# Feed-forward layernorm and hi rounding moved from Vector to Scalar, moments split in two, prep schedule shifted, score and maxima matmuls interleaved

A Trainium2 kernel in raw Bass, reviewed for correctness before it was run.

## The reference

~~~python
import numpy as np
import jax
import jax.numpy as jnp
def _softmax(x, axis=-1):
    return jax.nn.softmax(x, axis=axis)
def _gelu(x):
    return jax.nn.gelu(x, approximate=True)
def _silu(x):
    return jax.nn.silu(x)
def _sigmoid(x):
    return jax.nn.sigmoid(x)
def _layernorm(x, axis=-1, eps=1e-05):
    m = jnp.mean(x, axis=axis, keepdims=True)
    v = jnp.var(x, axis=axis, keepdims=True)
    return (x - m) / jnp.sqrt(v + eps)
def _scatter_add(tgt, idx, src, axis=0):
    return tgt.at[idx].add(src)
def _segment_sum(src, seg, n):
    return jax.ops.segment_sum(src, seg, n)
kernel_name = 'mk_macaron_d1_jaxref_r8_190ac3'
def setup_inputs(seed: int=0):
    np.random.seed(seed)
    _w = jnp.asarray
    def _L0_attn_setup():
        import jax, jax.numpy as jnp
        import numpy as np
        B, S, H, NH = (1, 512, 128, 16)
        DH = H // NH
        def _split_heads(x):
            b, s, h = x.shape
            return jnp.transpose(x.reshape(b, s, NH, DH), (0, 2, 1, 3))
        key = jax.random.key(seed)
        ks = jax.random.split(key, 9)
        sc = 0.02
        return {'queries': jax.random.normal(ks[0], (B, S, H), jnp.float32), 'keys': jax.random.normal(ks[1], (B, S, H), jnp.float32), 'values': jax.random.normal(ks[2], (B, S, H), jnp.float32), 'Wq_w': jax.random.normal(ks[3], (H, H), jnp.float32) * sc, 'Wq_b': jax.random.normal(ks[4], (H,), jnp.float32) * sc, 'Wk_w': jax.random.normal(ks[5], (H, H), jnp.float32) * sc, 'Wk_b': jax.random.normal(ks[6], (H,), jnp.float32) * sc, 'Wv_w': jax.random.normal(ks[7], (H, H), jnp.float32) * sc, 'Wv_b': jax.random.normal(ks[8], (H,), jnp.float32) * sc}
    _L0_attn_in = _L0_attn_setup()
    def _L0_ffn_setup():
        import jax, jax.numpy as jnp
        import numpy as np
        EPS = 1e-05
        LN_EPS = 1e-05
        NUM_EXPERTS = 8
        TOP_K = 2
        HIDDEN = 128
        INTER = 256
        def _swiglu(x, wg, wu, wd):
            return jax.nn.silu(x @ wg) * (x @ wu) @ wd
        key = jax.random.key(seed)
        ks = jax.random.split(key, 10)
        B, S, H, I, E = (8, 512, HIDDEN, INTER, NUM_EXPERTS)
        std_h = 1.0 / np.sqrt(H)
        std_i = 1.0 / np.sqrt(I)
        return {'x': jax.random.normal(ks[0], (B, S, H), dtype=jnp.float32), 'ln_scale': jnp.ones((H,), dtype=jnp.float32), 'ln_bias': jnp.zeros((H,), dtype=jnp.float32), 'gate_w': jax.random.normal(ks[1], (E, H), dtype=jnp.float32) * 0.01, 'Wg': jax.random.normal(ks[2], (E, H, I), dtype=jnp.float32) * std_h, 'Wu': jax.random.normal(ks[3], (E, H, I), dtype=jnp.float32) * std_h, 'Wd': jax.random.normal(ks[4], (E, I, H), dtype=jnp.float32) * std_i, 'sWg': jax.random.normal(ks[5], (H, I), dtype=jnp.float32) * std_h, 'sWu': jax.random.normal(ks[6], (H, I), dtype=jnp.float32) * std_h, 'sWd': jax.random.normal(ks[7], (I, H), dtype=jnp.float32) * std_i}
    _L0_ffn_in = _L0_ffn_setup()
    _d = {'L0_attn_queries': _L0_attn_in['queries'], 'L0_attn_keys': _L0_attn_in['keys'], 'L0_attn_values': _L0_attn_in['values'], 'L0_attn_Wq_w': _L0_attn_in['Wq_w'], 'L0_attn_Wq_b': _L0_attn_in['Wq_b'], 'L0_attn_Wk_w': _L0_attn_in['Wk_w'], 'L0_attn_Wk_b': _L0_attn_in['Wk_b'], 'L0_attn_Wv_w': _L0_attn_in['Wv_w'], 'L0_attn_Wv_b': _L0_attn_in['Wv_b'], 'L0_ffn_ln_scale': _L0_ffn_in['ln_scale'], 'L0_ffn_ln_bias': _L0_ffn_in['ln_bias'], 'L0_ffn_gate_w': _L0_ffn_in['gate_w'], 'L0_ffn_Wg': _L0_ffn_in['Wg'], 'L0_ffn_Wu': _L0_ffn_in['Wu'], 'L0_ffn_Wd': _L0_ffn_in['Wd'], 'L0_ffn_sWg': _L0_ffn_in['sWg'], 'L0_ffn_sWu': _L0_ffn_in['sWu'], 'L0_ffn_sWd': _L0_ffn_in['sWd']}
    _x0 = _d['L0_attn_queries']
    _d['L0_attn_queries'] = jax.random.normal(jax.random.fold_in(jax.random.key(seed), 1), (16, 256, 128), dtype=_x0.dtype)
    del _x0
    return _d
def reference(L0_attn_queries, L0_attn_keys, L0_attn_values, L0_attn_Wq_w, L0_attn_Wq_b, L0_attn_Wk_w, L0_attn_Wk_b, L0_attn_Wv_w, L0_attn_Wv_b, L0_ffn_ln_scale, L0_ffn_ln_bias, L0_ffn_gate_w, L0_ffn_Wg, L0_ffn_Wu, L0_ffn_Wd, L0_ffn_sWg, L0_ffn_sWu, L0_ffn_sWd):
    def _L0_attn_ref(queries, keys, values, Wq_w, Wq_b, Wk_w, Wk_b, Wv_w, Wv_b):
        import jax, jax.numpy as jnp
        import numpy as np
        B, S, H, NH = (1, 512, 128, 16)
        DH = H // NH
        def _split_heads(x):
            b, s, h = x.shape
            return jnp.transpose(x.reshape(b, s, NH, DH), (0, 2, 1, 3))
        q = jax.nn.relu(queries @ Wq_w.T + Wq_b)
        k = jax.nn.relu(keys @ Wk_w.T + Wk_b)
        v = jax.nn.relu(values @ Wv_w.T + Wv_b)
        qh, kh, vh = (_split_heads(q), _split_heads(k), _split_heads(v))
        score = jnp.einsum('bhsd,bhtd->bhst', qh, kh) / jnp.sqrt(jnp.float32(DH))
        attn = jax.nn.softmax(score, axis=-1)
        a = jnp.einsum('bhst,bhtd->bhsd', attn, vh)
        a = jnp.transpose(a, (0, 1, 3, 2)).reshape(q.shape[0], q.shape[1], q.shape[2])
        return a + queries
    def _L0_ffn_ref(x, ln_scale, ln_bias, gate_w, Wg, Wu, Wd, sWg, sWu, sWd):
        import jax, jax.numpy as jnp
        import numpy as np
        EPS = 1e-05
        LN_EPS = 1e-05
        NUM_EXPERTS = 8
        TOP_K = 2
        HIDDEN = 128
        INTER = 256
        def _swiglu(x, wg, wu, wd):
            return jax.nn.silu(x @ wg) * (x @ wu) @ wd
        B, S, H = x.shape
        xf = x.reshape(-1, H)
        mu = jnp.mean(xf, axis=-1, keepdims=True)
        var = jnp.var(xf, axis=-1, keepdims=True)
        xn = (xf - mu) * jax.lax.rsqrt(var + LN_EPS) * ln_scale + ln_bias
        logits = xn @ gate_w.T
        probs = jax.nn.softmax(logits, axis=-1)
        tk_probs, tk_idx = jax.lax.top_k(probs, TOP_K)
        tk_probs = tk_probs / (jnp.sum(tk_probs, axis=-1, keepdims=True) + EPS)
        onehot = tk_idx[..., None] == jnp.arange(NUM_EXPERTS)[None, None, :]
        w = jnp.sum(tk_probs[..., None] * onehot.astype(tk_probs.dtype), axis=1)
        out = _swiglu(xf, sWg, sWu, sWd)
        for e in range(NUM_EXPERTS):
            out = out + w[:, e:e + 1] * _swiglu(xf, Wg[e], Wu[e], Wd[e])
        return out.reshape(B, S, H)
    x = L0_attn_queries
    x = x + 0.5 * _L0_ffn_ref(_layernorm(x, axis=-1), L0_ffn_ln_scale, L0_ffn_ln_bias, L0_ffn_gate_w, L0_ffn_Wg, L0_ffn_Wu, L0_ffn_Wd, L0_ffn_sWg, L0_ffn_sWu, L0_ffn_sWd)
    x = x + _L0_attn_ref(_layernorm(x, axis=-1), L0_attn_keys, L0_attn_values, L0_attn_Wq_w, L0_attn_Wq_b, L0_attn_Wk_w, L0_attn_Wk_b, L0_attn_Wv_w, L0_attn_Wv_b)
    x = x + 0.5 * _L0_ffn_ref(_layernorm(x, axis=-1), L0_ffn_ln_scale, L0_ffn_ln_bias, L0_ffn_gate_w, L0_ffn_Wg, L0_ffn_Wu, L0_ffn_Wd, L0_ffn_sWg, L0_ffn_sWu, L0_ffn_sWd)
    return x
_drawn_inputs = setup_inputs
def setup_inputs(seed=0):
    import zlib
    import numpy as np
    out = dict(_drawn_inputs(seed))
    spreads = {'L0_ffn_ln_scale': (1.0, 0.2), 'L0_ffn_ln_bias': (0.0, 0.1)}
    factors = {'L0_attn_keys': 8.0,
     'L0_attn_values': 8.0,
     'L0_attn_Wq_w': 8.0,
     'L0_attn_Wq_b': 8.0,
     'L0_attn_Wk_w': 8.0,
     'L0_attn_Wk_b': 45.811,
     'L0_attn_Wv_w': 8.0,
     'L0_attn_Wv_b': 40.284}
    for name, (base, spread) in spreads.items():
        noise = np.random.default_rng([zlib.crc32(name.encode()), seed]).standard_normal(out[name].shape)
        drawn = base * np.exp(spread * noise) if base else spread * noise
        out[name] = jnp.asarray(drawn.astype(out[name].dtype))
    for name, factor in factors.items():
        out[name] = (out[name] * factor).astype(out[name].dtype)
    return out
~~~

## The kernel before

This version passed the check below.

Parts that the change does not touch are left out, as marked.

~~~python
from contextlib import ExitStack
import numpy as np
import concourse.bass as bass
from concourse import mybir
F32 = mybir.dt.float32
F32R = mybir.dt.float32r
ALU = mybir.AluOpType
ACT = mybir.ActivationFunctionType
AX = mybir.AxisListType
P = 128
NB, S, H = 16, 256, 128
KEYS, NH, DH = 512, 16, 8
NE, TOPK, INTER = 8, 2, 256
LN_EPS, TOPK_EPS = 1e-5, 1e-5
GT = 4
GTOK = GT * P
NG = NB * S // GTOK
EXP = NE + 1
STEPS = 2 * EXP
KB = KEYS // P
HI, HJ = 4, 4
WCOLS = 2 * INTER + 2 * H
LAG = 3
PRE = 6
RAW = 3
QROWS = 96
LN_VAR = 7
RT, RT_SILU = 27, 7
RING_KINDS = ("S", "PROJ", "YT", "MT")
IN_C, IN_K = 7 * 16, 8 * 16
POOL_SETS = 8
PLACED = 16 * 8
RECIPS = 6
def build(nc, d):
    with ExitStack() as ctx:
        def sb(name, shape, dt=F32):
            return ctx.enter_context(nc.sbuf_tensor(name, shape, dt))
        def sem(name):
            return ctx.enter_context(nc.semaphore(name))
        psum = ctx.enter_context(nc.psum_tensor("psum", [P, 8, 512], F32))
# ... lines 41 to 47 left out
        mean = sb("mean", [P, GT])
        mean2 = sb("mean2", [P, GT])
        stats = sb("stats", [P, GT, 6])
        ln_tmp = sb("ln_tmp", [P, 5, GT])
        var_eps = sb("var_eps", [P, GT])
        rstd = sb("rstd", [P, GT])
        rstd2 = sb("rstd2", [P, GT])
        z = sb("z", [P, GT, H])
        zT = sb("zT", [P, GTOK])
        staging = sb("staging", [P, RAW * WCOLS])
        w_raw = staging[:].rearrange("p (r c) -> p r c", r=RAW)
        zT_hi = sb("zT_hi", [P, 2, GTOK], F32R)
        zT_lo = sb("zT_lo", [P, 2, GTOK], F32R)
# ... lines 61 to 109 left out
        gates_scaled, ones_set, pool_set, sel_set = sem("gates_scaled"), sem("ones_set"), sem("pool_set"), sem("sel_set")
        w_rounded, w_split = sem("w_rounded"), sem("w_split")
        k_projected, v_projected, gates_summed = sem("k_projected"), sem("v_projected"), sem("gates_summed")
        k_ready, k_rounded, k_split, k_stacked = sem("k_ready"), sem("k_rounded"), sem("k_split"), sem("k_stacked")
        wq_rounded, wq_split, v_ready, v_padded, sums_read = (sem("wq_rounded"), sem("wq_split"), sem("v_ready"),
                                                              sem("v_padded"), sem("sums_read"))
        ln_stat, ln_var, ln_rstd, ln_done = sem("ln_stat"), sem("ln_var"), sem("ln_rstd"), sem("ln_done")
        ln_stat2, ln_var2, ln_rstd2 = sem("ln_stat2"), sem("ln_var2"), sem("ln_rstd2")
        z_turned, z_copied, z_rounded, z_split = sem("z_turned"), sem("z_copied"), sem("z_rounded"), sem("z_split")
        logits_ready, rt_step, rt_silu = sem("logits_ready"), sem("rt_step"), sem("rt_silu")
        route_turned, route_copied = sem("route_turned"), sem("route_copied")
        gate_ready, up_ready, bc_ready, down_done = sem("gate_ready"), sem("up_ready"), sem("bc_ready"), sem("down_done")
        silu_ready, up_used, h_ready = sem("silu_ready"), sem("up_used"), sem("h_ready")
# ... lines 123 to 133 left out
        G_BANK, U_BANK, BC_BANK, OUT_BANK, Z_BANK, R_BANK = (0, 1), (2, 3), 4, 5, 6, 7
        S_BANK, A_BANK, B_BANK, M_BANK = (0, 2), 4, 5, (6, 7)
        KP_BANK, VP_BANK, GS_BANK = (0, 1, 2, 3), 4, 5
        def bank(b, rows=P):
            return psum[0:rows, b, :]
        def of_group(buf, g):
            return buf[:, bass.ds(g, 1), :].rearrange("p a n -> p (a n)")
        block = ctx.enter_context(nc.Block())
        def ffn_windows(eng, window):
            window(0, 0, PRE, False)
            with eng.Fori(0, NG - 1) as g:
                window(g, PRE, PRE + STEPS, False)
            window(NG - 1, PRE, STEPS, True)
        def group_step(g, k):
            return (g + 1, k - STEPS) if k >= STEPS else (g, k)
        AT_STATS, AT_NORM, AT_STATS2, AT_TURN, AT_COPY, AT_SPLIT, AT_LOGITS = 6, 7, 8, 8, 9, 10, 10
        AT_ROUTE = {11: 0, 12: 1, 14: 2, 15: 3, 16: 4, 17: 5}
        AT_ROUTE_SILU, AT_ROUTE_TURN, AT_ROUTE_COPY = 13, 18, 19
        AT_OUT, AT_OUT_TURN, AT_UPDATE = STEPS + LAG, STEPS + LAG + 1, STEPS + LAG + 2
        AV_LAG = 2
        AT_RECIP, STEP0 = 3, 6
        def att_events(k, last):
            dg, r = divmod(k, HI * KB)
            i, kb = divmod(r, KB)
            u = HI * dg + i
            ahead = u + (2 if kb == KB - 1 else 1)
            m = [] if last and ahead >= HI else [("M", ahead, (kb + 1) % GT, j) for j in range(HJ)]
            recip = [("RECIP", dg - 1, 2 * (r - AT_RECIP) + n) for n in range(2) if 0 <= 2 * (r - AT_RECIP) < RECIPS]
            out = m[:2] + recip[:1]
            if not last:
                out += {6: [("LNS", dg + 1)], 7: [("LNN", dg + 1)], 8: [("YT", dg + 1, 0)], 9: [("YT", dg + 1, 1)]}.get(r, [])
            if kb == (2 if i == HI - 2 else 0) and not (last and u + 2 >= HI):
                out += [("PROJ", u + 2)]
            if kb == KB - 1 and not (last and u + 1 >= HI):
                out += [("MT", u + 1)]
            out += [("AV", k - AV_LAG)]
            if r % (2 * KB) == AV_LAG - 1:
                out += [("EVAC", 2 * dg + i // 2 - 1)]
            out += m[2:] + recip[1:] + [("S", u, kb, 0), ("S", u, kb, 1)]
            if r == STEP0 - 1:
                out += [("POST", dg - 1)]
            return out
        def number(events, start):
            out = []
            for ev in events:
                out.append((*ev, start) if ev[0] in RING_KINDS else ev)
                start += ev[0] in RING_KINDS
            return out
        EARLY_USES = 4
        first_maxima = [("M", 0, qt, j) for qt in range(GT) for j in range(HJ)]
        beside = {6: [("LNS", 0), ("LNN", 0)], 8: [("YT", 0, 0), ("YT", 0, 1)], 10: [("PROJ", 0)], 12: [("PROJ", 1)]}
        beside.update({k: first_maxima[2 * (k - 13):2 * (k - 12)] for k in range(13, STEPS)})
# ... lines 186 to 195 left out
        RING = sum(e[0] in RING_KINDS for e in middle)
# ... lines 197 to 201 left out
        RING_END = sum(e[0] in RING_KINDS for e in final)
        assert RING % 2 == 0
        def ring_uses(events):
# ... lines 205 to 210 left out
            return mt, sc
        def ring_bank(use):
            if use < EARLY_USES - RING0:
                return (Z_BANK, R_BANK)[(RING0 + use) % 2]
            return S_BANK[(RING0 + use) % 2]
        def att_windows(eng, window):
            window(0, opening)
            with eng.Fori(0, NG - 1) as g:
# ... lines 219 to 262 left out
        def _(pe):
# ... lines 264 to 275 left out
            def ffn(ph):
# ... lines 277 to 296 left out
                def gate_up(g, s):
# ... lines 298 to 308 left out
                    three(bank(G_BANK[s % 2]), w_hi[:, e, c:c + P], w_lo[:, e, c:c + P], zh, zl,
                          True, True).then_inc(gate_ready, 1)
                    if not opens:
                        pe.wait_ge(up_used, n - 1)
                    c = INTER + i * P
                    three(bank(U_BANK[s % 2]), w_hi[:, e, c:c + P], w_lo[:, e, c:c + P], zh, zl,
                          True, True).then_inc(up_ready, 1)
                def down(g, s):
                    n = g * STEPS + (s + base)
# ... lines 318 to 326 left out
                def broadcast(g, s):
# ... lines 328 to 333 left out
                    mm(bank(BC_BANK), expert_sel[:, e, :], of_group(route_T, g % 2),
                       start=True, stop=True).then_inc(bc_ready, 1)
                def finish(g, last_group):
                    pe.wait_ge(out_copied, g + groups + 1)
                    if last_group:
                        pe.wait_ge(h_ready, (groups + NG) * 2 * NE)
                    else:
                        pe.wait_ge(z_copied, g + groups + 2)
                    for t in range(GT):
                        last = turn(psum[:, BC_BANK if last_group else Z_BANK, t * P:(t + 1) * P], out_T[:, t * P:(t + 1) * P])
                    last.then_inc(out_turned, 1)
                def window(g, k0, k1, last):
                    for k in range(k0, k1):
                        gg, s = group_step(g, k)
# ... lines 348 to 367 left out
                    if last:
                        for k in range(STEPS - LAG, STEPS):
                            down(g, k)
                        finish(g, True)
                def run():
                    if ph == 1:
                        pe.wait_ge(s_freed, RING * (NG - 1) + RING0 + RING_END)
# ... lines 375 to 377 left out
            def attend(g0, events):
                mt_use, s_use = ring_uses(events)
                def claim(use):
                    if use >= 2 - RING0:
                        pe.wait_ge(s_freed, g0 * RING + (RING0 + use - 1))
                    return ring_bank(use)
                for ev in events:
                    kind, use = ev[0], ev[-1]
                    if kind == "NEXT" and ev[1] == "turn":
                        pe.wait_ge(m_freed, 64 * NG)
                    if kind == "NEXT" and ev[1] in second:
                        second[ev[1]]()
                    if kind == "S":
                        _, u, kb, jp, _ = ev
                        i = u % HI
                        if kb == 0 and jp == 0:
                            pe.wait_ge(s_freed, g0 * RING + (RING0 + mt_use[u] + 1))
                        b = claim(use)
                        for j in (2 * jp, 2 * jp + 1):
                            last = mm(bank(b + j % 2), k_stack[:, i, j, kb * P:(kb + 1) * P], q_stack[:, i, :],
                                      start=True, stop=True)
                        last.then_inc(s_filled, 1)
                    elif kind == "M":
                        _, u, qt, j = ev
                        i = u % HI
                        if qt == 0 and j == 0:
                            pe.wait_ge(q_ready, g0 * HI + (u + 1))
                        r = 16 * u + 4 * qt + j
# ... lines 406 to 410 left out
                        mm(bank(M_BANK[j % 2]), q_stack[0:QROWS, i, qt * P:(qt + 1) * P], k_stack[0:QROWS, i, j, :],
                           start=True, stop=True).then_inc(m_filled, 1)
                    elif kind == "PROJ":
                        i = ev[1] % HI
# ... lines 415 to 418 left out
                        three(bank(claim(use), QROWS), wq_hi[:, i, :], wq_lo[:, i, :], yT_hi, yT_lo,
                              True, True).then_inc(s_filled, 1)
                    elif kind == "YT":
                        _, dg, half, _ = ev
                        pe.wait_ge(ln_done, g0 + (dg + NG + 1))
                        b = claim(use)
                        for t in range(2):
                            last = turn(psum[:, b, t * P:(t + 1) * P], z[:, 2 * half + t, :])
                        last.then_inc(s_filled, 1)
                    elif kind == "MT":
                        pe.wait_ge(max_lo, g0 * HI + (ev[1] + 1))
# ... lines 430 to 433 left out
                        for t in range(GT):
                            last = turn(psum[:, b, t * P:(t + 1) * P], max_stage[:, t, :].bitcast(F32))
                        last.then_inc(s_filled, 1)
                    elif kind == "AV":
                        k = ev[1]
# ... lines 439 to 454 left out
            for i in range(HI):
                mm(bank(KP_BANK[i], QROWS), wk[:, i, :], keysT, start=True, stop=True).then_inc(k_projected, 1)
            for kb in range(KB):
                last = mm(psum[:, VP_BANK, kb * H:(kb + 1) * H], valuesT[:, kb * P:(kb + 1) * P], wvT[:],
# ... lines 459 to 468 left out
        def _(act):
            for to, of in ((wk[:].rearrange("p i c -> p (i c)"), "wk"), (keysT, "keysT"), (wvT[:], "wvT"), (valuesT, "valuesT"),
                           (wq_raw.rearrange("p i c -> p (i c)"), "wq"), (bq[:], "bq"), (bk[:], "bk"), (bv[:], "bv")):
                act.dma_start(to, d[of]).then_inc(in_k, 16)
            def round_expert(e):
                act.wait_ge(in_w[e % RAW], 48 * (e // RAW + 1))
                nc.scalar.copy(w_hi[:, e, :], w_raw[:, e % RAW, :]).then_inc(w_rounded, 1)
            def ffn(ph):
                base, groups = ph * NG * STEPS, ph * NG
                def copy_z(g):
                    act.wait_ge(z_turned, g + groups + 1)
                    act.wait_ge(z_split, g + groups)
                    act.wait_ge(logits_ready, g + groups)
                    if ph == 1:
                        act.wait_ge(y_split, 2 * NG)
                    nc.scalar.copy(zT[:], bank(Z_BANK)).then_inc(z_copied, 1)
                def route_silu(g):
                    act.wait_ge(rt_step, g * RT + (groups * RT + RT_SILU))
                    nc.scalar.activation(r_silu[:], r_c[:], ACT.Silu).then_inc(rt_silu, 1)
                def copy_route(g):
                    act.wait_ge(route_turned, g + groups + 1)
                    nc.scalar.copy(of_group(route_T, g % 2), bank(R_BANK)).then_inc(route_copied, 1)
                def copy_out(g):
                    act.wait_ge(down_done, g * STEPS + (base + STEPS))
                    act.wait_ge(out_turned, g + groups)
                    nc.scalar.copy(out_T[:], bank(OUT_BANK)).then_inc(out_copied, 1)
                def gates(g, s):
                    n = g * STEPS + (s + base)
                    act.wait_ge(gate_ready, n + 1)
                    if not (ph == 0 and isinstance(g, int) and g == 0 and s < 2):
                        act.wait_ge(up_used, n - 1)
                    nc.scalar.activation(silu[:, s % 2, :], bank(G_BANK[s % 2]), ACT.Silu).then_inc(silu_ready, 1)
                def round_h(g, s):
                    n = g * STEPS + (s + base)
# ... lines 503 to 506 left out
                    if not (ph == 0 and isinstance(g, int) and g == 0 and s < LAG):
                        act.wait_ge(down_done, n - (LAG - 1))
                    nc.scalar.copy(h_hi[:, s % LAG, :], h[:, s % LAG, :]).then_inc(hi_ready, 1)
                def window(g, k0, k1, last):
                    for k in range(k0, k1):
                        if last and ph == 0:
                            attend(0, beside.get(k - 1, []))
                            if 7 <= k < 7 + HJ:
                                j = k - 7
                                act.wait_ge(k_split, HI + 1)
                                nc.scalar.activation(k_stack[:, :, j, :], k_parts[:].bitcast(F32), ACT.Copy,
                                                     scale=head_ind[:, j:j + 1]).then_inc(k_stacked, 1)
                        if k == AT_OUT:
                            copy_out(g)
# ... lines 521 to 534 left out
                            v_heads = v_fp.rearrange("p k (j i c) -> p k i j c", i=HI, j=HJ)
                            for i in range(HI):
                                c = DH * (i % 2)
                                nc.scalar.activation(v_pad[:, :, i, :, c:c + DH], v_heads[:, :, i, :, :],
                                                     ACT.Relu).then_inc(v_padded, 1)
                        if not last:
                            if k == AT_COPY:
                                copy_z(g + 1)
                            if k == AT_ROUTE_SILU:
                                route_silu(g + 1)
                    if last:
                        round_h(g, STEPS - 1)
                        copy_out(g)
                        if ph == 0:
                            attend(0, beside.get(STEPS - 1, []))
                return {"copy": lambda: copy_z(0), "run": lambda: ffn_windows(act, window)}
            first, second = ffn(0), ffn(1)
            def attend(g0, events):
                for ev in events:
                    kind, use = ev[0], ev[-1]
                    if kind == "NEXT" and ev[1] in second:
                        second[ev[1]]()
                    if kind in RING_KINDS:
                        act.wait_ge(s_filled, g0 * RING + (RING0 + use + 1))
                        b = ring_bank(use)
                    if kind == "S":
# ... lines 561 to 564 left out
                        nc.scalar.activation(probs[:, kb % 2, 2 * jp:2 * jp + 2, :], psum[:, b:b + 2, :], ACT.Exp,
                                             scale=float(DH) ** -0.5).then_inc(s_freed, 1)
                    elif kind == "PROJ":
                        u = ev[1]
# ... lines 569 to 572 left out
                        nc.scalar.activation(q_stack[0:QROWS, u % HI, :], bank(b, QROWS), ACT.Relu,
                                             bias=bq[:, u % HI:u % HI + 1]).then_inc(q_rounded, 1)
                        nc.scalar.activation(q_fp[:, u % 2, :], psum[0:32, b, :], ACT.Relu,
                                             bias=bq[0:32, u % HI:u % HI + 1]).then_inc(s_freed, 1)
                    elif kind == "YT":
                        _, dg, half, _ = ev
                        act.wait_ge(y_split, g0 * 2 + 2 * dg)
                        cols = slice(2 * half * P, 2 * (half + 1) * P)
                        nc.scalar.copy(yT_hi[:, cols], psum[:, b, 0:2 * P]).then_inc(y_rounded, 1)
                        nc.scalar.copy(zT[:, cols], psum[:, b, 0:2 * P]).then_inc(s_freed, 1)
                    elif kind == "MT":
                        nc.scalar.copy(q_stack[QROWS:P, ev[1] % HI, :], psum[QROWS:P, b, :]).then_inc(s_freed, 1)
                    elif kind == "EVAC":
                        n = ev[1]
                        act.wait_ge(av_done, g0 * 16 + 8 * (n + 1))
                        act.wait_ge(num_placed, g0 * PLACED + PLACED * (n // 2))
                        act.wait_ge(den_placed, g0 * PLACED + PLACED * (n // 2))
                        nc.scalar.copy(acc_b if n % 2 else acc_a, bank(B_BANK if n % 2 else A_BANK)).then_inc(acc_copied, 1)
            round_expert(0)
            first["copy"]()
            for e in range(1, RAW):
                round_expert(e)
            act.wait_ge(in_k, IN_K)
            for i in range(HI):
                act.wait_ge(k_projected, i + 1)
                nc.scalar.activation(k_fp[:, i, :], bank(KP_BANK[i], QROWS), ACT.Relu, bias=bk[:, i:i + 1]).then_inc(k_ready, 1)
                nc.scalar.activation(k_parts[0:QROWS, i, :], bank(KP_BANK[i], QROWS), ACT.Relu, bias=bk[:, i:i + 1]).then_inc(k_ready, 1)
            first["run"]()
            att_windows(act, attend)
            second["run"]()
        @block.vector
        def _(dve):
            tt, ts = nc.vector.tensor_tensor, nc.vector.tensor_scalar
            stt, cp = nc.vector.scalar_tensor_tensor, nc.vector.tensor_copy
            def spread(v, n):
                return v.unsqueeze(2).broadcast_to([P, GT, n])
            nc.vector.memset(ones[:], 1.0).then_inc(ones_set, 1)
            dve.wait_ge(in_c, IN_C)
            ts(gate_s[:, 0, :], gate_t[:], ln_scale[:], None, ALU.mult).then_inc(gates_scaled, 1)
            ts(gate_s[:, 1, :], gate_t[:], ln_bias[:], None, ALU.mult).then_inc(gates_scaled, 1)
            def moments(n, rows, stat_sem, var_sem, mean_out):
                for t in range(GT):
                    nc.vector.bn_stats(stats[:, t, :], rows[:, t * H:(t + 1) * H]).then_inc(stat_sem, 1)
                dve.wait_ge(stat_sem, n * GT + GT)
                mean_e, mean_o, m2_e, m2_o = (stats[:, :, c] for c in (1, 4, 2, 5))
                total, apart, apart2, m2, var = (ln_tmp[:, c, :] for c in range(5))
                tt(total, mean_e, mean_o, ALU.add).then_inc(var_sem, 1)
                tt(apart, mean_e, mean_o, ALU.subtract).then_inc(var_sem, 1)
                tt(m2, m2_e, m2_o, ALU.add).then_inc(var_sem, 1)
                dve.wait_ge(var_sem, n * LN_VAR + 3)
                ts(mean_out[:], total, 0.5, None, ALU.mult).then_inc(var_sem, 1)
                stt(out=apart2, in0=apart, scalar=0.25, in1=apart, op0=ALU.mult, op1=ALU.mult).then_inc(var_sem, 1)
                ts(var, m2, 1.0 / H, LN_EPS, ALU.mult, ALU.add).then_inc(var_sem, 1)
                dve.wait_ge(var_sem, n * LN_VAR + 6)
                tt(var_eps[:], var, apart2, ALU.add).then_inc(var_sem, 1)
            def norm_stats(n, g):
                moments(n, of_group(x, g), ln_stat, ln_var, mean)
            def norm(n, g):
                dve.wait_ge(ln_rstd, n + 1)
                for t in range(GT):
                    last = ts(z[:, t, :], of_group(x, g)[:, t * H:(t + 1) * H], mean[:, t:t + 1], rstd[:, t:t + 1],
                              ALU.subtract, ALU.mult)
                last.then_inc(ln_done, 1)
            def ffn(ph):
                base, groups = ph * NG * STEPS, ph * NG
                def prep_stats(g):
                    if ph == 0 and isinstance(g, int):
                        dve.wait_ge(in_x[g], 16)
                    if ph == 1:
                        dve.wait_ge(x_attended, g + 1)
                    norm_stats(g + 2 * groups, g)
                def prep_norm(g):
                    dve.wait_ge(z_turned, g + groups)
                    if ph == 1:
                        dve.wait_ge(y_added, NG)
                    norm(g + 2 * groups, g)
                def prep_stats2(g):
                    dve.wait_ge(ln_done, g + (2 * groups + 1))
                    moments(g + groups, z[:].rearrange("p t f -> p (t f)"), ln_stat2, ln_var2, mean2)
                def prep_round(g):
                    dve.wait_ge(z_copied, g + groups + 1)
                    cp(of_group(zT_hi, g % 2), zT[:]).then_inc(z_rounded, 1)
                def prep_route(g, part):
                    n = g + groups
                    def done(ins):
                        ins.then_inc(rt_step, 1)
                    def after(step):
                        dve.wait_ge(rt_step, n * RT + step)
# ... lines 661 to 725 left out
                def product(g, s):
# ... lines 727 to 731 left out
                    if s < 2:
                        tt(h[:, s % LAG, :], silu[:, s % 2, :], bank(U_BANK[s % 2]), ALU.mult).then_inc(up_used, 1)
                    else:
                        dve.wait_ge(h_ready, g * (2 * NE) + (groups * 2 * NE + s - 2))
                        tt(act_up[:], silu[:, s % 2, :], bank(U_BANK[s % 2]), ALU.mult).then_inc(up_used, 1)
                        dve.wait_ge(bc_ready, g * NE + (groups * NE + s // 2))
                        dve.wait_ge(up_used, n + 1)
                        tt(h[:, s % LAG, :], act_up[:], bank(BC_BANK), ALU.mult).then_inc(h_ready, 1)
                def update(g, last_group):
                    dve.wait_ge(out_turned, g + groups + 1)
                    stt(out=of_group(x, g), in0=bank(BC_BANK if last_group else Z_BANK), scalar=0.5, in1=of_group(x, g),
                        op0=ALU.mult, op1=ALU.add).then_inc(x_updated, 1)
                def window(g, k0, k1, last):
                    for k in range(k0, k1):
# ... lines 746 to 756 left out
                            keys_values()
                        if ph == 1 and k < RECIPS:
                            reciprocals(NG - 1, k)
                        if not last:
                            if k == AT_STATS:
                                prep_stats(g + 1)
                            if k == AT_NORM:
                                prep_norm(g + 1)
                            if k == AT_STATS2:
                                prep_stats2(g + 1)
                            if k == AT_SPLIT:
                                prep_round(g + 1)
                            if k in AT_ROUTE:
                                prep_route(g + 1, AT_ROUTE[k])
                            if k == AT_UPDATE:
                                update(g, False)
                    if last:
                        update(g, True)
                        if ph == 0:
                            attend(0, beside.get(STEPS - 1, []))
                def open_route():
                    prep_route(0, 0)
                    prep_route(0, 1)
                return {"stats": lambda: prep_stats(0), "norm": lambda: prep_norm(0), "stats2": lambda: prep_stats2(0),
                        "split": lambda: prep_round(0), "route": open_route, "run": lambda: ffn_windows(dve, window)}
            first, second = ffn(0), ffn(1)
            def split_expert(e):
                dve.wait_ge(w_rounded, e + 1)
                tt(w_lo[:, e, :], w_raw[:, e % RAW, :], w_hi[:, e, :].bitcast(F32), ALU.subtract).then_inc(w_split, 1)
            def keys_values():
                nc.vector.memset(k_parts[QROWS:P, :, :].bitcast(F32), 1.0).then_inc(k_split, 1)
# ... lines 788 to 798 left out
                last = ts(expert_sel[:, e, :], ones[:], expert_ind[:, e:e + 1], None, ALU.mult)
            last.then_inc(sel_set, 1)
            dve.wait_ge(gates_summed, 1)
            cp(gate_sum[:].rearrange("p a e -> p (a e)"), psum[:, GS_BANK, 0:2 * NE]).then_inc(sums_read, 1)
            first["stats2"]()
            split_expert(0)
            first["split"]()
            dve.wait_ge(sums_read, 1)
            first["route"]()
            split_expert(1)
            split_expert(2)
            dve.wait_ge(in_k, IN_K)
            dve.wait_ge(v_projected, 1)
            tt(v_fp, bank(VP_BANK).rearrange("p (k c) -> p k c", k=KB), bv[:].unsqueeze(1).broadcast_to([P, KB, H]),
               ALU.add).then_inc(v_ready, 1)
            cp(wq_hi[:], wq_raw).then_inc(wq_rounded, 1)
            dve.wait_ge(wq_rounded, 1)
            tt(wq_lo[:], wq_raw, wq_hi[:].bitcast(F32), ALU.subtract).then_inc(wq_split, 1)
            def attend(g0, events):
                mt_use, _ = ring_uses(events)
                for ev in events:
# ... lines 820 to 822 left out
                    if kind == "M":
                        _, u, qt, j = ev
                        dve.wait_ge(m_filled, g0 * 64 + (16 * u + 4 * qt + j + 1))
                        nc.vector.tensor_reduce(neg_max[:, u % 2, qt, j:j + 1], bank(M_BANK[j % 2]), AX.X, ALU.max,
                                                negate=True).then_inc(m_freed, 1)
                        if qt == GT - 1 and j == HJ - 1:
                            dve.wait_ge(m_freed, g0 * 64 + 16 * (u + 1))
                            if u >= 1:
                                dve.wait_ge(s_filled, g0 * RING + (RING0 + mt_use[u - 1] + 1))
                            cp(max_stage[:, :, QROWS:QROWS + HJ], neg_max[:, u % 2]).then_inc(max_hi, 1)
                            dve.wait_ge(max_hi, g0 * HI + (u + 1))
                            tt(max_stage[:, :, QROWS + HJ:QROWS + 2 * HJ], neg_max[:, u % 2],
                               max_stage[:, :, QROWS:QROWS + HJ].bitcast(F32), ALU.subtract).then_inc(max_lo, 1)
                    elif kind == "LNS":
                        norm_stats(g0 + (ev[1] + NG), g0 + ev[1])
                    elif kind == "LNN":
                        g = g0 + ev[1]
                        dve.wait_ge(y_added, g)
                        norm(g + NG, g)
                    elif kind == "RECIP":
                        reciprocals(g0 + ev[1], ev[2])
# ... lines 844 to 847 left out
        def _(pool):
            nc.gpsimd.memset(minus_half[:], -0.5).then_inc(pool_set, 1)
            nc.gpsimd.memset(route[:].bitcast(F32), 0.0).then_inc(pool_set, 1)
            nc.gpsimd.memset(max_stage[:].bitcast(F32), 0.0).then_inc(pool_set, 1)
            nc.gpsimd.memset(v_pad[:], 0.0).then_inc(pool_set, 1)
            pool.wait_ge(pool_set, 4)
            for i in range(HI):
                c = 2 * DH + DH * (i % 2)
                nc.gpsimd.memset(v_pad[:, :, i, :, c:c + DH], 1.0).then_inc(pool_set, 1)
            pool.wait_ge(pool_set, POOL_SETS)
            def inverse_root(n, var_sem, out, out_sem):
                pool.wait_ge(var_sem, n * LN_VAR + LN_VAR)
                nc.gpsimd.tensor_tensor(out[:], var_eps[:], minus_half[:], ALU.pow).then_inc(out_sem, 1)
            def ffn(ph):
                base, groups = ph * NG * STEPS, ph * NG
                def prep_stats(g):
                    inverse_root(g + 2 * groups, ln_var, rstd, ln_rstd)
                def prep_norm(g):
                    inverse_root(g + groups, ln_var2, rstd2, ln_rstd2)
                def prep_split(g):
                    pool.wait_ge(z_rounded, g + groups + 1)
                    nc.gpsimd.tensor_tensor(of_group(zT_lo, g % 2), zT[:], of_group(zT_hi, g % 2).bitcast(F32),
                                            ALU.subtract).then_inc(z_split, 1)
                def split_h(g, s):
                    n = g * STEPS + (s + base)
                    pool.wait_ge(hi_ready, n + 1)
                    nc.gpsimd.tensor_tensor(h_lo[:, s % LAG, :], h[:, s % LAG, :], h_hi[:, s % LAG, :].bitcast(F32),
                                            ALU.subtract).then_inc(lo_ready, 1)
                def window(g, k0, k1, last):
                    for k in range(k0, k1):
                        if last and ph == 0:
                            attend(0, beside.get(k - 1, []))
                        if k >= 1:
                            split_h(*group_step(g, k - 1))
                        if not last:
                            if k == AT_STATS:
                                prep_stats(g + 1)
                            if k == AT_STATS2:
                                prep_norm(g + 1)
                            if k == AT_SPLIT:
                                prep_split(g + 1)
                        if ph == 1 and k == PRE - 1:
                            post(NG - 1)
                    if last:
                        split_h(g, STEPS - 1)
                        if ph == 0:
# ... lines 894 to 897 left out
            def attend(g0, events):
                for ev in events:
# ... lines 900 to 906 left out
                    elif kind == "PROJ":
                        u = ev[1]
                        i = u % HI
                        pool.wait_ge(s_freed, g0 * RING + (RING0 + use + 1))
                        pool.wait_ge(q_rounded, g0 * HI + (u + 1))
                        nc.gpsimd.tensor_tensor(q_stack[0:32, i, :], q_fp[:, u % 2, :],
                                                q_stack[0:32, i, :].bitcast(F32), ALU.subtract).then_inc(q_ready, 1)
                    elif kind == "YT":
                        g, half = g0 + ev[1], ev[2]
                        cols = slice(2 * half * P, 2 * (half + 1) * P)
                        pool.wait_ge(s_freed, g0 * RING + (RING0 + use + 1))
                        pool.wait_ge(y_rounded, 2 * g + (half + 1))
                        nc.gpsimd.tensor_tensor(yT_lo[:, cols], zT[:, cols], yT_hi[:, cols].bitcast(F32),
                                                ALU.subtract).then_inc(y_split, 1)
                        if half == 1:
                            nc.gpsimd.tensor_tensor(of_group(x, g), of_group(x, g), z[:].rearrange("p t f -> p (t f)"),
                                                    ALU.add).then_inc(y_added, 1)
            def post(g):
                pool.wait_ge(recip_done, g * RECIPS + RECIPS)
                pool.wait_ge(num_placed, g * PLACED + PLACED)
                nc.gpsimd.tensor_tensor(num, num, rden, ALU.mult).then_inc(att_done, 1)
                pool.wait_ge(att_done, g + 1)
                pool.wait_ge(y_added, g + 1)
                for t in range(2):
                    xs = of_group(x, g).rearrange("p (b k t) -> p b k t", b=2, t=2)[:, :, :, t]
# ... lines 932 to 939 left out
def kernel(L0_attn_queries, L0_attn_keys, L0_attn_values, L0_attn_Wq_w, L0_attn_Wq_b, L0_attn_Wk_w, L0_attn_Wk_b,
# ... lines 941 to 950 left out
    def stack_bias(b):
        b = arr(b).reshape(HJ, HI, DH).transpose(0, 2, 1).reshape(HJ * DH, HI)
        return np.ascontiguousarray(np.tile(b, (3, 1)))
# ... lines 954 to 959 left out
    arrays = {
# ... lines 961 to 963 left out
        "bv": np.ascontiguousarray(np.tile(arr(L0_attn_Wv_b)[None, :], (P, 1))),
# ... lines 965 to 971 left out
    d = {n: nc.dram_tensor(f"in_{n}", a.shape, mybir.dt.from_np(a.dtype), kind="ExternalInput").ap() for n, a in arrays.items()}
    d["out"] = nc.dram_tensor("out_x", (NB, S, H), F32, kind="ExternalOutput").ap()
# ... lines 974 to 977 left out
~~~

## The change

The change unloads the Vector engine while the next token group is prepared. Vector now produces only the moments, the variance and a small `shift = -mean * rstd`, and Scalar applies the normalisation as one `Identity` activation with per-partition scale and bias. Scalar also writes the rounded `zT_hi` straight from the PSUM bank, and statistics and variance sit in separate steps so that neither engine stalls on the other. In attention the two matmuls of each score pair become events `SA` and `S`, with maxima matmuls spread between them to keep the PE fed.

~~~diff
--- before.py
+++ after.py
@@ -50,8 +50,9 @@
         stats = sb("stats", [P, GT, 6])
         ln_tmp = sb("ln_tmp", [P, 5, GT])
         var_eps = sb("var_eps", [P, GT])
         rstd = sb("rstd", [P, GT])
+        shift = sb("shift", [P, GT])
         rstd2 = sb("rstd2", [P, GT])
         z = sb("z", [P, GT, H])
         zT = sb("zT", [P, GTOK])
         staging = sb("staging", [P, RAW * WCOLS])
@@ -112,9 +113,9 @@
         k_projected, v_projected, gates_summed = sem("k_projected"), sem("v_projected"), sem("gates_summed")
         k_ready, k_rounded, k_split, k_stacked = sem("k_ready"), sem("k_rounded"), sem("k_split"), sem("k_stacked")
         wq_rounded, wq_split, v_ready, v_padded, sums_read = (sem("wq_rounded"), sem("wq_split"), sem("v_ready"),
                                                               sem("v_padded"), sem("sums_read"))
-        ln_stat, ln_var, ln_rstd, ln_done = sem("ln_stat"), sem("ln_var"), sem("ln_rstd"), sem("ln_done")
+        ln_stat, ln_var, ln_rstd, ln_shift, ln_done = sem("ln_stat"), sem("ln_var"), sem("ln_rstd"), sem("ln_shift"), sem("ln_done")
         ln_stat2, ln_var2, ln_rstd2 = sem("ln_stat2"), sem("ln_var2"), sem("ln_rstd2")
         z_turned, z_copied, z_rounded, z_split = sem("z_turned"), sem("z_copied"), sem("z_rounded"), sem("z_split")
         logits_ready, rt_step, rt_silu = sem("logits_ready"), sem("rt_step"), sem("rt_silu")
         route_turned, route_copied = sem("route_turned"), sem("route_copied")
@@ -145,11 +146,11 @@
                 window(g, PRE, PRE + STEPS, False)
             window(NG - 1, PRE, STEPS, True)
         def group_step(g, k):
             return (g + 1, k - STEPS) if k >= STEPS else (g, k)
-        AT_STATS, AT_NORM, AT_STATS2, AT_TURN, AT_COPY, AT_SPLIT, AT_LOGITS = 6, 7, 8, 8, 9, 10, 10
-        AT_ROUTE = {11: 0, 12: 1, 14: 2, 15: 3, 16: 4, 17: 5}
-        AT_ROUTE_SILU, AT_ROUTE_TURN, AT_ROUTE_COPY = 13, 18, 19
+        AT_STATS, AT_VAR, AT_NORM, AT_STATS2, AT_VAR2, AT_TURN, AT_COPY, AT_SPLIT, AT_LOGITS = 6, 7, 8, 9, 10, 9, 9, 10, 11
+        AT_ROUTE = {12: 0, 13: 1, 15: 2, 16: 3, 17: 4, 18: 5}
+        AT_ROUTE_SILU, AT_ROUTE_TURN, AT_ROUTE_COPY = 14, 19, 20
         AT_OUT, AT_OUT_TURN, AT_UPDATE = STEPS + LAG, STEPS + LAG + 1, STEPS + LAG + 2
         AV_LAG = 2
         AT_RECIP, STEP0 = 3, 6
         def att_events(k, last):
@@ -158,9 +159,9 @@
             u = HI * dg + i
             ahead = u + (2 if kb == KB - 1 else 1)
             m = [] if last and ahead >= HI else [("M", ahead, (kb + 1) % GT, j) for j in range(HJ)]
             recip = [("RECIP", dg - 1, 2 * (r - AT_RECIP) + n) for n in range(2) if 0 <= 2 * (r - AT_RECIP) < RECIPS]
-            out = m[:2] + recip[:1]
+            out = m[:1] + recip[:1]
             if not last:
                 out += {6: [("LNS", dg + 1)], 7: [("LNN", dg + 1)], 8: [("YT", dg + 1, 0)], 9: [("YT", dg + 1, 1)]}.get(r, [])
             if kb == (2 if i == HI - 2 else 0) and not (last and u + 2 >= HI):
                 out += [("PROJ", u + 2)]
@@ -168,16 +169,16 @@
                 out += [("MT", u + 1)]
             out += [("AV", k - AV_LAG)]
             if r % (2 * KB) == AV_LAG - 1:
                 out += [("EVAC", 2 * dg + i // 2 - 1)]
-            out += m[2:] + recip[1:] + [("S", u, kb, 0), ("S", u, kb, 1)]
+            out += m[1:2] + [("SA", u, kb, 0)] + m[2:3] + recip[1:] + [("S", u, kb, 0), ("SA", u, kb, 1)] + m[3:] + [("S", u, kb, 1)]
             if r == STEP0 - 1:
                 out += [("POST", dg - 1)]
             return out
         def number(events, start):
             out = []
             for ev in events:
-                out.append((*ev, start) if ev[0] in RING_KINDS else ev)
+                out.append((*ev, start) if ev[0] in RING_KINDS or ev[0] == "SA" else ev)
                 start += ev[0] in RING_KINDS
             return out
         EARLY_USES = 4
         first_maxima = [("M", 0, qt, j) for qt in range(GT) for j in range(HJ)]
@@ -386,18 +387,19 @@
                     if kind == "NEXT" and ev[1] == "turn":
                         pe.wait_ge(m_freed, 64 * NG)
                     if kind == "NEXT" and ev[1] in second:
                         second[ev[1]]()
-                    if kind == "S":
+                    if kind == "SA":
                         _, u, kb, jp, _ = ev
                         i = u % HI
                         if kb == 0 and jp == 0:
                             pe.wait_ge(s_freed, g0 * RING + (RING0 + mt_use[u] + 1))
-                        b = claim(use)
-                        for j in (2 * jp, 2 * jp + 1):
-                            last = mm(bank(b + j % 2), k_stack[:, i, j, kb * P:(kb + 1) * P], q_stack[:, i, :],
-                                      start=True, stop=True)
-                        last.then_inc(s_filled, 1)
+                        mm(bank(claim(use)), k_stack[:, i, 2 * jp, kb * P:(kb + 1) * P], q_stack[:, i, :], start=True, stop=True)
+                    elif kind == "S":
+                        _, u, kb, jp, _ = ev
+                        i = u % HI
+                        mm(bank(ring_bank(use) + 1), k_stack[:, i, 2 * jp + 1, kb * P:(kb + 1) * P], q_stack[:, i, :],
+                           start=True, stop=True).then_inc(s_filled, 1)
                     elif kind == "M":
                         _, u, qt, j = ev
                         i = u % HI
                         if qt == 0 and j == 0:
@@ -474,14 +476,25 @@
                 act.wait_ge(in_w[e % RAW], 48 * (e // RAW + 1))
                 nc.scalar.copy(w_hi[:, e, :], w_raw[:, e % RAW, :]).then_inc(w_rounded, 1)
             def ffn(ph):
                 base, groups = ph * NG * STEPS, ph * NG
+                def norm(g):
+                    act.wait_ge(ln_shift, g + groups + 1)
+                    act.wait_ge(z_turned, g + groups)
+                    act.wait_ge(ln_var2, g * LN_VAR + groups * LN_VAR)
+                    if ph == 1:
+                        act.wait_ge(y_added, NG)
+                    for t in range(GT):
+                        last = nc.scalar.activation(z[:, t, :], of_group(x, g)[:, t * H:(t + 1) * H], ACT.Identity,
+                                                    bias=shift[:, t:t + 1], scale=rstd[:, t:t + 1])
+                    last.then_inc(ln_done, 1)
                 def copy_z(g):
                     act.wait_ge(z_turned, g + groups + 1)
                     act.wait_ge(z_split, g + groups)
                     act.wait_ge(logits_ready, g + groups)
                     if ph == 1:
                         act.wait_ge(y_split, 2 * NG)
+                    nc.scalar.copy(of_group(zT_hi, g % 2), bank(Z_BANK)).then_inc(z_rounded, 1)
                     nc.scalar.copy(zT[:], bank(Z_BANK)).then_inc(z_copied, 1)
                 def route_silu(g):
                     act.wait_ge(rt_step, g * RT + (groups * RT + RT_SILU))
                     nc.scalar.activation(r_silu[:], r_c[:], ACT.Silu).then_inc(rt_silu, 1)
@@ -537,8 +550,10 @@
                                 c = DH * (i % 2)
                                 nc.scalar.activation(v_pad[:, :, i, :, c:c + DH], v_heads[:, :, i, :, :],
                                                      ACT.Relu).then_inc(v_padded, 1)
                         if not last:
+                            if k == AT_NORM:
+                                norm(g + 1)
                             if k == AT_COPY:
                                 copy_z(g + 1)
                             if k == AT_ROUTE_SILU:
                                 route_silu(g + 1)
@@ -546,9 +561,9 @@
                         round_h(g, STEPS - 1)
                         copy_out(g)
                         if ph == 0:
                             attend(0, beside.get(STEPS - 1, []))
-                return {"copy": lambda: copy_z(0), "run": lambda: ffn_windows(act, window)}
+                return {"norm": lambda: norm(0), "copy": lambda: copy_z(0), "run": lambda: ffn_windows(act, window)}
             first, second = ffn(0), ffn(1)
             def attend(g0, events):
                 for ev in events:
                     kind, use = ev[0], ev[-1]
@@ -587,8 +602,9 @@
                         act.wait_ge(av_done, g0 * 16 + 8 * (n + 1))
                         act.wait_ge(num_placed, g0 * PLACED + PLACED * (n // 2))
                         act.wait_ge(den_placed, g0 * PLACED + PLACED * (n // 2))
                         nc.scalar.copy(acc_b if n % 2 else acc_a, bank(B_BANK if n % 2 else A_BANK)).then_inc(acc_copied, 1)
+            first["norm"]()
             round_expert(0)
             first["copy"]()
             for e in range(1, RAW):
                 round_expert(e)
@@ -609,11 +625,12 @@
             nc.vector.memset(ones[:], 1.0).then_inc(ones_set, 1)
             dve.wait_ge(in_c, IN_C)
             ts(gate_s[:, 0, :], gate_t[:], ln_scale[:], None, ALU.mult).then_inc(gates_scaled, 1)
             ts(gate_s[:, 1, :], gate_t[:], ln_bias[:], None, ALU.mult).then_inc(gates_scaled, 1)
-            def moments(n, rows, stat_sem, var_sem, mean_out):
+            def moments(rows, stat_sem):
                 for t in range(GT):
                     nc.vector.bn_stats(stats[:, t, :], rows[:, t * H:(t + 1) * H]).then_inc(stat_sem, 1)
+            def variance(n, stat_sem, var_sem, mean_out):
                 dve.wait_ge(stat_sem, n * GT + GT)
                 mean_e, mean_o, m2_e, m2_o = (stats[:, :, c] for c in (1, 4, 2, 5))
                 total, apart, apart2, m2, var = (ln_tmp[:, c, :] for c in range(5))
                 tt(total, mean_e, mean_o, ALU.add).then_inc(var_sem, 1)
@@ -624,10 +641,8 @@
                 stt(out=apart2, in0=apart, scalar=0.25, in1=apart, op0=ALU.mult, op1=ALU.mult).then_inc(var_sem, 1)
                 ts(var, m2, 1.0 / H, LN_EPS, ALU.mult, ALU.add).then_inc(var_sem, 1)
                 dve.wait_ge(var_sem, n * LN_VAR + 6)
                 tt(var_eps[:], var, apart2, ALU.add).then_inc(var_sem, 1)
-            def norm_stats(n, g):
-                moments(n, of_group(x, g), ln_stat, ln_var, mean)
             def norm(n, g):
                 dve.wait_ge(ln_rstd, n + 1)
                 for t in range(GT):
                     last = ts(z[:, t, :], of_group(x, g)[:, t * H:(t + 1) * H], mean[:, t:t + 1], rstd[:, t:t + 1],
@@ -639,20 +654,19 @@
                     if ph == 0 and isinstance(g, int):
                         dve.wait_ge(in_x[g], 16)
                     if ph == 1:
                         dve.wait_ge(x_attended, g + 1)
-                    norm_stats(g + 2 * groups, g)
-                def prep_norm(g):
-                    dve.wait_ge(z_turned, g + groups)
-                    if ph == 1:
-                        dve.wait_ge(y_added, NG)
-                    norm(g + 2 * groups, g)
+                    moments(of_group(x, g), ln_stat)
+                def prep_var(g):
+                    variance(g + 2 * groups, ln_stat, ln_var, mean)
+                def prep_shift(g):
+                    dve.wait_ge(ln_rstd, g + (2 * groups + 1))
+                    stt(out=shift[:], in0=mean[:], scalar=-1.0, in1=rstd[:], op0=ALU.mult, op1=ALU.mult).then_inc(ln_shift, 1)
                 def prep_stats2(g):
                     dve.wait_ge(ln_done, g + (2 * groups + 1))
-                    moments(g + groups, z[:].rearrange("p t f -> p (t f)"), ln_stat2, ln_var2, mean2)
-                def prep_round(g):
-                    dve.wait_ge(z_copied, g + groups + 1)
-                    cp(of_group(zT_hi, g % 2), zT[:]).then_inc(z_rounded, 1)
+                    moments(z[:].rearrange("p t f -> p (t f)"), ln_stat2)
+                def prep_var2(g):
+                    variance(g + groups, ln_stat2, ln_var2, mean2)
                 def prep_route(g, part):
                     n = g + groups
                     def done(ins):
                         ins.then_inc(rt_step, 1)
@@ -759,14 +773,16 @@
                             reciprocals(NG - 1, k)
                         if not last:
                             if k == AT_STATS:
                                 prep_stats(g + 1)
+                            if k == AT_VAR:
+                                prep_var(g + 1)
                             if k == AT_NORM:
-                                prep_norm(g + 1)
+                                prep_shift(g + 1)
                             if k == AT_STATS2:
                                 prep_stats2(g + 1)
-                            if k == AT_SPLIT:
-                                prep_round(g + 1)
+                            if k == AT_VAR2:
+                                prep_var2(g + 1)
                             if k in AT_ROUTE:
                                 prep_route(g + 1, AT_ROUTE[k])
                             if k == AT_UPDATE:
                                 update(g, False)
@@ -776,10 +792,15 @@
                             attend(0, beside.get(STEPS - 1, []))
                 def open_route():
                     prep_route(0, 0)
                     prep_route(0, 1)
-                return {"stats": lambda: prep_stats(0), "norm": lambda: prep_norm(0), "stats2": lambda: prep_stats2(0),
-                        "split": lambda: prep_round(0), "route": open_route, "run": lambda: ffn_windows(dve, window)}
+                def open_stats():
+                    prep_stats(0)
+                    prep_var(0)
+                def open_stats2():
+                    prep_stats2(0)
+                    prep_var2(0)
+                return {"stats": open_stats, "norm": lambda: prep_shift(0), "stats2": open_stats2, "route": open_route, "run": lambda: ffn_windows(dve, window)}
             first, second = ffn(0), ffn(1)
             def split_expert(e):
                 dve.wait_ge(w_rounded, e + 1)
                 tt(w_lo[:, e, :], w_raw[:, e % RAW, :], w_hi[:, e, :].bitcast(F32), ALU.subtract).then_inc(w_split, 1)
@@ -801,9 +822,8 @@
             dve.wait_ge(gates_summed, 1)
             cp(gate_sum[:].rearrange("p a e -> p (a e)"), psum[:, GS_BANK, 0:2 * NE]).then_inc(sums_read, 1)
             first["stats2"]()
             split_expert(0)
-            first["split"]()
             dve.wait_ge(sums_read, 1)
             first["route"]()
             split_expert(1)
             split_expert(2)
@@ -833,9 +853,10 @@
                             dve.wait_ge(max_hi, g0 * HI + (u + 1))
                             tt(max_stage[:, :, QROWS + HJ:QROWS + 2 * HJ], neg_max[:, u % 2],
                                max_stage[:, :, QROWS:QROWS + HJ].bitcast(F32), ALU.subtract).then_inc(max_lo, 1)
                     elif kind == "LNS":
-                        norm_stats(g0 + (ev[1] + NG), g0 + ev[1])
+                        moments(of_group(x, g0 + ev[1]), ln_stat)
+                        variance(g0 + (ev[1] + NG), ln_stat, ln_var, mean)
                     elif kind == "LNN":
                         g = g0 + ev[1]
                         dve.wait_ge(y_added, g)
                         norm(g + NG, g)
@@ -865,8 +886,9 @@
                 def prep_norm(g):
                     inverse_root(g + groups, ln_var2, rstd2, ln_rstd2)
                 def prep_split(g):
                     pool.wait_ge(z_rounded, g + groups + 1)
+                    pool.wait_ge(z_copied, g + groups + 1)
                     nc.gpsimd.tensor_tensor(of_group(zT_lo, g % 2), zT[:], of_group(zT_hi, g % 2).bitcast(F32),
                                             ALU.subtract).then_inc(z_split, 1)
                 def split_h(g, s):
                     n = g * STEPS + (s + base)
@@ -879,13 +901,12 @@
                             attend(0, beside.get(k - 1, []))
                         if k >= 1:
                             split_h(*group_step(g, k - 1))
                         if not last:
-                            if k == AT_STATS:
+                            if k == AT_VAR:
                                 prep_stats(g + 1)
-                            if k == AT_STATS2:
+                            if k == AT_SPLIT:
                                 prep_norm(g + 1)
-                            if k == AT_SPLIT:
                                 prep_split(g + 1)
                         if ph == 1 and k == PRE - 1:
                             post(NG - 1)
                     if last:
~~~

## The check

The check is the build for the chip, then a run in the instruction-level simulator with its race detector on. The run must end, and the outputs must be finite and agree with the reference within bounds. The ways it can end:

A. it passes
B. a data race: two accesses to the same memory (SBUF, PSUM or DRAM) that nothing orders, a PSUM bank conflict among them
C. a semaphore race: a wait that different increments can meet, or an increment or clear that is not ordered with a wait and can change what the wait sees
D. deadlock or hang: instructions wait on each other for ever, whether the build finds the cycle, the simulator stops, or the run times out
E. NaN or inf turns up in an output or on the way
F. wrong values: finite, but they differ from the reference by more than the check allows
G. a read of memory that was never written or still holds another tile's data, or an access out of bounds
H. the build refuses the kernel: no space, an operand or instruction that the hardware rules do not allow, or a check of the builder such as low-precision accumulation
I. the chip stops the program with an error

## The review, before the run

**`z`: now written by Scalar, read by PE `turn` and Vector `bn_stats`.**
- Scalar waits `z_turned >= g+groups` for the PE read and `ln_var2 >= (g+groups)*7` for the Vector read. The seventh increment of `variance` comes after its wait on `ln_stat2`, so all four `bn_stats` are done.
- In phase 1, `y_added >= NG` covers Pool's read of `z`. Scalar's own `s_filled` waits cover the `YT` turns.
- Only the last of four activations increments `ln_done`. In-order completion on Scalar is already relied on: in `YT`, PE reuses the bank on `s_freed` alone, although the first copy signals only `y_rounded`.

**`ln_done`: two engines now increment it.** Scalar gives 1..8, Vector attention 9..16, Scalar 17..24.
- Vector passes `ln_done >= 8` in `prep_stats2(7)` before any attention norm.
- Scalar's 17th follows `ln_shift >= 9`, which Vector issues after its 16th.
- The waits `g+2*groups+1` and `g0+dg+NG+1` match.

**`rstd`, `mean`, `shift`.**
- Scalar's read of `rstd` is ordered through Vector's `ln_rstd` wait and then `ln_shift`.
- All three are rewritten only after Vector has waited `ln_done` in `prep_stats2`.
- `mean` is covered because Pool waits for all seven `ln_var` increments.

**`stats`, `ln_tmp`, `var_eps`.**
- `variance` reads `stats` in its first three instructions and waits for them, so `prep_stats2` at step 9 may overwrite.
- `prep_shift` waits `ln_rstd` before `prep_var2` rewrites `var_eps`.
- The next group's variance follows the routing, which must wait `ln_rstd2` to use `rstd2`.

**`zT_hi`.** Slot `(g+1)%2` was last read by group g-1's gate and up matmuls. By step 9 Scalar has waited `gate_ready` and `up_used` well into group g. `z_split` covers Pool's old read, and Pool now waits both `z_rounded` and `z_copied`.

**`Z_BANK`.** Both copies precede the `z_copied` increment that `finish` waits on. The next turn follows `update` through Vector order, `ln_shift`, then `ln_done`.

**`x`.** Scalar's read is behind Vector's `in_x`/`x_attended` waits. `update` is behind `ln_done`.

**Step order inside a trip.** Each wait points to an earlier step or to the same step of another engine:
- Vector variance at 7, Pool root at 7, Vector shift at 8, Scalar norm at 8.
- PE turn at 9, Scalar copy at 9, Vector moments at 9.
- Vector variance at 10, Pool root and split at 10, logits at 11, routing 12 to 18.

At start-up, Scalar's `first["norm"]` precedes `round_expert(0)`. Vector needs `w_rounded` only after `stats2`, so there is no cycle.

**`SA`/`S`.**
- `number` gives `SA` the use number of the next `S`, and only `M` and `RECIP` lie between them, neither a ring kind. `RING` is unchanged.
- `SA` claims the pair and keeps the MT wait for `kb == 0 and jp == 0`. `S` writes bank+1 and increments `s_filled` once.
- The third maximum, placed between them, needs the reduce of the first, which does not depend on this `S`. The last maximum of `kb=2` still precedes `MT` at `kb=3`.
- The visible Scalar and Vector branches ignore `SA`.

**Numerics and build.** `x*rstd - mean*rstd` adds only fp32 roundoff. `stt` computes `(mean*-1)*rstd`. Scalar copies into F32R already exist, as do pointer scales and biases. One [P,4] tile and one semaphore are added.

**Least trusted place.** `AT_ROUTE_COPY` moves from 19 to 20, the step in which group g+1 reaches s=2 and first needs its broadcast. If PE issued `broadcast` before `gate_up` in that step, and Scalar ran `gates` before `copy_route`, the two would wait on each other. With `gate_up` first there is no cycle. That order is in omitted lines, but broadcasting first would stall PE on the previous product at every expert, so `gate_up` first is the likely order.

Chances: A 82%, B 5%, C 2%, D 6%, E 0.5%, F 2%, G 0.5%, H 1.5%, I 0.5%.

Forecast: A

## The result

The version passed the check.

## Why

The pass shows that the run ended, that no race was reported and that the values agreed. Which line carries each ordering is read from the code, since no run with a part left out is shown.

**`z` and the shared `ln_done`.** Scalar now overwrites `z` while PE and Vector may still read the old group, and in phase 1 Pool's read of the attention `z` must be over too, which `act.wait_ge(y_added, NG)` covers.
- `act.wait_ge(z_turned, g + groups)` covers PE's transposes.
- `act.wait_ge(ln_var2, g * LN_VAR + groups * LN_VAR)` covers Vector's `bn_stats`. The seventh `ln_var2` increment of a group comes after Vector's own wait on `ln_stat2`.
- The wait on `ln_shift` gives the same order by a longer path, since Vector raises `ln_shift` for group g after its own `ln_stat2` wait for group g-1. The `ln_var2` wait states that order directly.
- `ln_done` is raised by Scalar to 8, by Vector to 16 and by Scalar to 24. The handovers are ordered by `prep_stats2(7)` on one side and `ln_shift` on the other, so no wait can be met by the wrong increment.

**`rstd`, `mean`, `shift`.** Scalar reads `rstd` and `shift` behind `ln_shift`, and Vector raised that only after `ln_rstd`. Vector then waits on `ln_done` in `prep_stats2`, before any rewrite of `mean` or `shift`. Pool rewrites `rstd` only after a later `ln_var` count.

**`zT` and `zT_hi`.** `z_rounded` used to follow `z_copied`; now it precedes it. The new line `pool.wait_ge(z_copied, g + groups + 1)` is therefore needed. With `z_rounded` alone, Pool could subtract from `zT` while Scalar was still writing it.

**Step order.** Vector's `prep_shift` and Scalar's `norm` share step 8 through `AT_NORM`, and Scalar's call stands at the end of its step. A call on Scalar one step earlier would wait on Vector's step 8. If Vector takes its product first there, that product needs Scalar's `silu` of step 8, and the two would hang (not run). Pool waits for `prep_var2` in step 10, but PE uses `h_lo` only `LAG` = 3 steps later, so this wait closes no cycle.

**Split score pair.**
- `SA` claims the banks and raises nothing. `S` writes the second bank and raises `s_filled` once.
- Scalar's exponential over `psum[:, b:b + 2, :]` then relies on PE finishing its matmuls in order.
- `number` gives both events one use, because only `M` and `RECIP` stand between them. A ring event placed there would have given `S` another use and so the wrong bank.
- By the two `M_BANK` entries, the fourth maximum needs the second one's reduce, which comes before `recip[1:]` and before this `S` in event order. The wait therefore points backwards.
- The maxima of unit u+1 end at `kb=2`, ahead of the `MT` at `kb=3`.

**Numbers.** `x*rstd + (-mean*rstd)` is the same normalisation with slightly different fp32 rounding. `zT_hi` is rounded from the same PSUM data as `zT`, so `zT_lo` is still formed as `zT` minus `zT_hi`, as before.

**Not settled.** The order of `broadcast` and `gate_up` inside PE's step is in lines left out, as are the `NEXT` lists, PE's waits before the feed-forward turns of `z` and most of the routing's waits. The pass shows that these close no cycle with `AT_ROUTE_COPY` at 20 and that no race was reported, but not by which lines. No margin and no speed gain is measured.

## On a chip

No chip run is shown. `SA` carries no increment of its own, so the pair rests on matmuls completing in program order, which the Trainium skill, "TensorE: Matmul & The Clock Gate", states for the chip. Timing and the accuracy of ScalarE's `Identity` with pointer scale and bias on silicon remain not run.

## The review in hindsight

The forecast was right. What decided it was following each buffer whose writer changed engine back to a wait. For `z` it tied `ln_var2` to the `ln_stat2` wait inside `variance`, and for `ln_done` it counted 1..8, 9..16 and 17..24 across the two engines. It also saw that Pool now waits on both `z_rounded` and `z_copied`, though without saying why the second became necessary.

The check of `SA`/`S` was sound: it named the kinds that lie between the two events and asked which reduce the middle maximum needs.

One step was weaker. The danger at `AT_ROUTE_COPY` was named correctly, but it was dismissed because broadcasting first "would stall PE on the previous product at every expert". That is an argument about speed, not a line of code. The deciding lines are left out, so a reserve on D was proper, and the pass agrees without showing which order holds.

## What to carry to other kernels

When work moves from one engine to another, list every buffer it writes or reads and find the wait, direct or through another engine, that now orders each other access to it, since the old engine's order may no longer cover them. When two semaphores swap their order of increment, look for consumers that waited on the later one and took the earlier for granted. When a paired event is split, check that nothing between the halves takes a ring number, and that every wait between them points to work earlier in code order.
